# A change to a kernel

A Trainium2 kernel in raw Bass. Each change is traced through the code before it is run; then its result is given, and at the end why.

## The inputs

From the reference program:

~~~python
kernel_name = 'mk_gps_d1_gnn_r32_2ffeb4'
~~~

The reference program's inputs, by name, type and shape:

~~~text
x: float32 [512, 1024]
src: int32 [8192]
dst: int32 [8192]
L0_gnn_W_hh: float32 [2048, 1024]
L0_gnn_b_hh: float32 [1024]
L0_gnn_W_oo: float32 [2048, 1024]
L0_gnn_b_oo: float32 [1024]
L0_gnn_W_ho: float32 [2048, 1024]
L0_gnn_b_ho: float32 [1024]
L0_gnn_W_a: float32 [1024, 1]
L0_gnn_b_a: float32 [1]
L0_gnn_W_hn: float32 [2048, 1024]
L0_gnn_b_hn: float32 [1024]
L0_gnn_W_on: float32 [2048, 1024]
L0_gnn_b_on: float32 [1024]
L0_mix_w_qkv: float32 [1024, 3072]
L0_mix_b_qkv: float32 [3072]
L0_mix_w_proj: float32 [1024, 1024]
L0_mix_b_proj: float32 [1024]
L0_ffn_ln1_g: float32 [1024]
L0_ffn_ln1_b: float32 [1024]
L0_ffn_w1: float32 [128, 1024]
L0_ffn_b1: float32 [128]
L0_ffn_ln2_g: float32 [128]
L0_ffn_ln2_b: float32 [128]
L0_ffn_w2: float32 [1024, 128]
L0_ffn_b2: float32 [1024]
~~~

## The kernel

This version passes the check below. Parts that the changes do not touch are left out, as marked.

~~~python
import numpy as np
import concourse.bass as bass
from concourse import mybir
F32 = mybir.dt.float32
F32R = mybir.dt.float32r
BF16 = mybir.dt.bfloat16
FP16 = mybir.dt.float16
I32 = mybir.dt.int32
U32 = mybir.dt.uint32
ALU = mybir.AluOpType
ACT = mybir.ActivationFunctionType
AX = mybir.AxisListType
RMAX = bass.bass_isa.ReduceOp.max
RADD = bass.bass_isa.ReduceOp.add
P = 128
N = 512
D = 1024
H = 128
HEADS = 16
HD = D // HEADS
MT = N // P
KT = D // P
CW = 512
HALF = KT * CW // 2
E = 8192
ET = E // P
# ... lines 27 to 32 stand in the diff
TABLES = 8
(HHT0, HHB0, HHT1, HHB1, K0, HN0, V0, HN1, K1, V1, Q0, Q1, ON0, ON1, PR0, PR1,
 BON0, BON1, BHN0, BHN1) = range(TABLES, TABLES + 20)
CHUNKS = TABLES + 20
BIASED = [c for c in range(TABLES) if c % 4 < 2] + [HHT0, HHT1, K0, HN0, V0, HN1, K1, V1, ON0, ON1, PR0, PR1]
# ... lines 38 to 42 left out
ROWS.update({c: [0, 1] for c in HH})
FIRST = {}
_n = 0
# ... lines 46 to 58 stand in the diff
                                     (3, "r1"), (3, "r2"), (2, "r3"), (3, "r3"))]
USES = [("k", a, j) for a in range(2) for j in range(4)] + [("q", 0, j) for j in range(4)] + \
# ... lines 61 to 64 left out
def build(nc, x, src, dst, wt, bias_rows, bq, w_a, b_a, ln1_g, ln1_b, w1, b1, ln2_g, ln2_b, w2, b2, out):
# ... lines 66 to 71 left out
    def region(nbytes):
        at = place[0]
        place[0] += (nbytes + 31) // 32 * 32
        assert place[0] <= 229344, place[0]
        return at
    def sb(name, shape, dt, at=None):
# ... lines 78 to 84 stand in the diff
    bhn1 = sb("bhn1", [P, 2, HALF], F32, at_w_hi)
    w_lo = sb("w_lo", [P, 2, KT * CW], F32R)
    at_b = region(16384 + 64)
# ... lines 88 to 100 left out
    at_edge = region(4096 + 2048)
    wa_bc = sb("wa_bc", [P, D], F32, at_edge)
    other = sb("other_node", [P, 2, N], BF16, at_edge + 4096)
# ... lines 104 to 110 stand in the diff
    y2 = [sb(f"y2_{m}", [P, H], F32, at_stage + 1024 * m + 512) for m in range(MT)]
    at_big = region(32768)
# ... lines 113 to 118 stand in the diff
    hbuf = sb("hbuf", [P, MT, D], F32, at_big + 16384)
# ... lines 120 to 125 stand in the diff
    oT_hi = [sb(f"oT_hi{k}", [P, N], F32R, (at_b + 8192, at_big + SLOTS * 4096)[k // 4] + 2048 * (k % 4))
             for k in range(KT)]
    oT_lo = [sb(f"oT_lo{k}", [P, N], F32R, (at_q, at_b)[k // 4] + 2048 * (k % 4)) for k in range(KT)]
# ... lines 129 to 134 stand in the diff
    b2_bc = sb("b2_bc", [P, D], F32, at_kv)
    b1_bc = sb("b1_bc", [P, H], F32, at_kv + 4096)
    g2_bc = sb("g2_bc", [P, H], F32, at_kv + 4608)
# ... lines 138 to 143 left out
    b_hl = sb("b_hl", [P, 2, CW], F32R, at_bhl)
    at_run = region(4096)
# ... lines 146 to 153 stand in the diff
    sel8 = sb("sel8", [P, 4, P], F32R, at_bhl)
    z0 = sb("z0", [P, KT, P], F32, at_bhl)
    rz_hl = sb("rz_hl", [P, N], F32R, at_bhl + 2048)
    ident = sb("ident", [P, P], F32)
    ident16 = sb("ident16", [P, P], BF16)
    ones_b = sb("ones_b", [64, P], F32R)
    ones_r = sb("ones_r", [P, P], F32R)
    zeros = sb("zeros", [P, P], FP16)
    w1T = sb("w1T", [P, KT, H], BF16)
# ... lines 163 to 180 stand in the diff
    nhalf = sb("nhalf", [P, MT], F32)
# ... lines 182 to 186 left out
    wmean = sb("wmean", [P, 2], F32)
# ... lines 188 to 194 stand in the diff
    small_loaded = sem("small_loaded")
# ... lines 196 to 200 left out
    idx_ready = sem("idx_ready")
# ... lines 202 to 204 left out
    xn_stored = sem("xn_stored")
    xT_psum = sem("xT_psum")
    xT_hi_done = sem("xT_hi_done")
    xT_lo_done = sem("xT_lo_done")
# ... lines 209 to 222 left out
    wtot_done = sem("wtot_done")
# ... lines 224 to 230 stand in the diff
    edge_mask = sem("edge_mask")
    edge_max = sem("edge_max")
# ... lines 233 to 244 left out
    mx_gathered = sem("mx_gathered")
    ex_asked = sem("ex_asked")
    ex_done = sem("ex_done")
# ... lines 248 to 258 stand in the diff
    bhn1_loaded = sem("bhn1_loaded")
# ... lines 260 to 263 left out
    x_added = sem("x_added")
# ... lines 265 to 278 left out
    q2T_done = sem("q2T_done")
# ... lines 280 to 286 stand in the diff
    qT = (qT0, qT1)
# ... lines 288 to 294 stand in the diff
        return t[:, 4 * g:4 * g + 4, m * P:(m + 1) * P]
# ... lines 296 to 303 left out
    bank_of, bank_free, last = {}, {}, {}
# ... lines 305 to 416 left out
    def _(pool):
        pool.memset(ident[:, :], 0.0).then_inc(pool_step, 1)
        pool.memset(ident16[:, :], 0.0).then_inc(pool_step, 1)
# ... lines 420 to 422 left out
        pool.wait_ge(pool_step, 2)
        pool.affine_select(out=ident[:, :], in_=ident[:, :], compare_op=ALU.not_equal, fill=1.0,
                           base=0, pattern=[[-1, P]], channel_multiplier=1).then_inc(consts_ready, 1)
# ... lines 426 to 431 stand in the diff
                pool.wait_ge(consts_ready, 5)
            sel_v = sel8[row:row + 8, :, :].rearrange("r j (g e) -> r j g e", g=2)
            pool.affine_select(out=sel_v, in_=sel_v, compare_op=ALU.not_equal, fill=1.0,
                               base=0, pattern=[[-2, 4], [-1, 2], [0, HD]], channel_multiplier=1).then_inc(consts_ready, 1)
        pool.wait_ge(consts_ready, 6)
        for m in range(MT):
            pool.wait_ge(rstd_asked, m + 1)
# ... lines 439 to 497 stand in the diff
                n = MT * int(c == PR1) + i
                pool.wait_ge(evac_done, evac_no(c, i) + HEAD)
                pool.wait_ge(x_part_loaded, 16 * MT * (1 + int(c == PR1)))
                s = (stored_no(c) + i) % 2
                pool.tensor_tensor(stage[:, s, :], stage[:, s, :], x_part[:, i, :], ALU.add).then_inc(x_added, 1)
        for k in range(KT):
            pool.wait_ge(xn_hi_done, k + 1)
            pool.tensor_tensor(xn_lo[k][:, :, :], xn_raw[:, :, k * P:(k + 1) * P], f32(xn_hi[k][:, :, :]), ALU.subtract).then_inc(xn_lo_done, 1)
# ... lines 506 to 517 left out
    def _(act):
# ... lines 519 to 525 left out
        def step(ins):
            steps[0] += 1
            ins.then_inc(act_step, 1)
            act.wait_ge(act_step, steps[0])
# ... lines 530 to 538 left out
        def split_chunk(c):
            split_hi(16 * (c + 1), FIRST[c - 1] + HEAD, c % 2, (bias_no(c), bias_no(c) % 2) if c in BIASED else None)
# ... lines 541 to 635 left out
        def exponents(n, a, b):
            act.wait_ge(ex_asked, n)
            act.activation(ex[:, a:b], ex[:, a:b], ACT.Exp).then_inc(ex_done, 1)
        exponents(1, 0, T_EARLY)
# ... lines 640 to 654 stand in the diff
        def gelu(j):
# ... lines 656 to 658 left out
        def copy_q2T(j):
            act.wait_ge(q2T_psum, j + 1)
            act.activation(q2T[ORDER[j]][:, :], bank[6][:, 0:P // 2].bitcast(BF16), ACT.Copy).then_inc(q2T_done, 1)
# ... lines 662 to 674 left out
    def _(dve):
        steps = [0]
        asked = [0]
        def step(ins):
            steps[0] += 1
            ins.then_inc(dve_step, 1)
            dve.wait_ge(dve_step, steps[0])
        def ask(ins):
            asked[0] += 1
# ... lines 684 to 692 stand in the diff
        dve.memset(run[:, :], NEG).then_inc(dve_step, 1)
# ... lines 694 to 713 left out
        def split_lo(hi_count, slot, bias=None):
# ... lines 715 to 718 left out
            for h in range(2):
                dve.wait_ge(w_hi_done, hi_count + h)
                dve.tensor_tensor(w_lo[:, slot, h * HALF:(h + 1) * HALF], raw[:, h, :],
                                  f32(w_hi[:, slot, h * HALF:(h + 1) * HALF]), ALU.subtract).then_inc(w_lo_done, 1)
        def split_chunk(c):
            split_lo(2 * c + 1, c % 2, (bias_no(c), bias_no(c) % 2) if c in BIASED else None)
        def lo_half(h):
            dve.wait_ge(w_hi_done, h + 1)
            dve.tensor_tensor(w_lo[:, 0, h * HALF:(h + 1) * HALF], raw[:, h, :],
                              f32(w_hi[:, 0, h * HALF:(h + 1) * HALF]), ALU.subtract).then_inc(w_lo_done, 1)
        def transposed_lo(m):
# ... lines 730 to 735 stand in the diff
        lo_half(0)
# ... lines 737 to 740 left out
        dve.tensor_tensor(b_hl[32:64, 0, :], b_raw[32:64, :], f32(b_hl[32:64, 0, :]), ALU.subtract).then_inc(bias_lo_done, 1)
# ... lines 742 to 747 left out
        split_chunk(1)
# ... lines 749 to 778 stand in the diff
                dve.wait_ge(dst_added[s], 16 * ((t + u) // SLOTS + 1))
# ... lines 780 to 793 stand in the diff
        next_pair = [0]
# ... lines 795 to 805 left out
        def split_feat(side):
            dest, hi = ((feat_src_lo, feat_src_hi), (feat_dst_lo, feat_dst_hi))[side]
            for b in range(4):
                dve.wait_ge(feat_hi_done, 4 * side + b + 1)
                two = (slice(None), slice(2 * b, 2 * b + 2), slice(None))
                dve.tensor_tensor(dest[two].rearrange("p k e -> p (k e)"), bank[4 + b][:, :],
                                  f32(hi[two]).rearrange("p k e -> p (k e)"), ALU.subtract).then_inc(feat_lo_done, 1)
        def hh_logits(half, i):
            c = (HHB0, HHB1)[half]
            dve.wait_ge(prod_ready, FIRST[c] + i + 1 + HEAD)
            dve.scalar_tensor_tensor(out=other[:, i, :], in0=bank[bank_of[c, i]][:, :], scalar=0.0,
                                     in1=wa_bc[:, half * CW:(half + 1) * CW], op0=ALU.max, op1=ALU.mult,
                                     accum_out=logit_hh[:, half, i:i + 1]).then_inc(hh_read, 1)
# ... lines 819 to 825 stand in the diff
                take_max(t)
# ... lines 827 to 849 left out
        def invert_den(a):
# ... lines 851 to 856 left out
            dve.tensor_tensor(rz_hl[96:104, :], rz, f32(rz_hl[64:72, :]), ALU.subtract).then_inc(rz_done, 1)
        def take_maxima(first, end):
# ... lines 859 to 871 stand in the diff
            if c == HHT0:
# ... lines 873 to 894 left out
            if c in MAXIMA:
                take_maxima(*MAXIMA[c])
# ... lines 897 to 925 stand in the diff
            for part in range(2):
                a = h * HALF + part * HALF // 2
                ins = dve.tensor_tensor(w_lo[:, BON1 % 2, a:a + HALF // 2], raw[:, h, part * HALF // 2:(part + 1) * HALF // 2],
                                        f32(w_hi[:, BON1 % 2, a:a + HALF // 2]), ALU.subtract)
                if part:
# ... lines 931 to 951 stand in the diff
            for c in range(2):
                q = 2 * j + c
                cols = slice(c * CW, (c + 1) * CW)
                dve.wait_ge(prod_ready, FIRST[BON0] + q + 1 + HEAD)
                dve.tensor_tensor(top[:, m, cols], bank[q % 3][:, :], top[:, m, cols], ALU.add).then_inc(bot_evac, 1)
# ... lines 957 to 1056 left out
    def _(pe):
# ... lines 1058 to 1068 left out
        def split_product(dest, pairs, start, stop):
            last = None
            for i, (lh, ll, rh, rl) in enumerate(pairs):
                last_one = stop and i == len(pairs) - 1
                pe.matmul(dest, lh, rh, start=start and i == 0, stop=False)
                pe.matmul(dest, lh, rl, start=False, stop=False)
                last = pe.matmul(dest, ll, rh, start=False, stop=last_one)
            return last
        def rows_product(b, slot, m, lhs_hi, lhs_lo, bias_slot=None, start=True, stop=True, each_k=None, bias_last=False):
            if bias_slot is not None and not bias_last:
                pe.matmul(bank[b][:, :], ones_b[:, :], b_hl[0:64, bias_slot, :], start=True, stop=False)
            for k in range(KT):
# ... lines 1081 to 1084 left out
                last = split_product(bank[b][:, :], [pair], start and (bias_slot is None or bias_last) and k == 0,
                                     stop and not bias_last and k == KT - 1)
            if bias_last:
                pe.wait_ge(bias_lo_done, 1)
                last = pe.matmul(bank[b][:, :], ones_b[:, :], b_hl[0:64, bias_slot, :], start=False, stop=True)
# ... lines 1090 to 1095 stand in the diff
                for u in range(2):
                    ins = pe.transpose(bank[4 + k // 2][:, (k % 2) * E_HH + u * P:(k % 2) * E_HH + (u + 1) * P],
                                       feat_raw[:, side, u, k * P:(k + 1) * P], ident[:, :])
            ins.then_inc(feat_psum, 1)
        def wait_split(c, i, also=None):
            def at(k):
# ... lines 1102 to 1106 left out
        def wait_first(m, k):
            if k == 4 and m < MT - 1:
                transpose_rows(m + 1)
            if k % 4 == 0:
# ... lines 1111 to 1118 stand in the diff
                    pe.wait_ge(evac_done, i * 16 + (4 * cc + m + 1))
                    rows_product(m, cc % 2, m, *xT, cc if cc < 2 else None,
                                 each_k=(lambda k: wait_first(m, k)) if i == cc == 0 else wait_split(4 * i + cc, m),
                                 bias_last=i == cc == m == 0).then_inc(prod_ready, 1)
# ... lines 1123 to 1176 left out
        for c in range(TABLES, BON0):
# ... lines 1178 to 1206 left out
            if c == V1:
                kv_product(1)
# ... lines 1209 to 1237 stand in the diff
                last = pe.transpose(bank[4][:, :].bitcast(BF16)[:, k * P:(k + 1) * P], q8[m][:, k * P:(k + 1) * P], ident16[:, :])
            last.then_inc(qT_psum, 1)
# ... lines 1240 to 1242 left out
            for k in range(KT):
                last = pe.matmul(bank[5][:, 0:H], q8T[m][:, k, :], w1T[:, k, :], start=k == 0, stop=k == KT - 1)
# ... lines 1245 to 1303 left out
    for kind in ("ho", "oo"):
# ... lines 1305 to 1317 left out
    rows = []
    for kind in ("ho", "oo"):
# ... lines 1320 to 1352 left out
~~~

## The check

Each version is built for the chip and then run in the instruction-level simulator with its race detector on. The run must end, and the outputs must be finite and agree with the reference within bounds. A version can fail by a data race, a semaphore race, a deadlock, NaN or inf, wrong values, a read of memory that it has not written, or a refusal by the build. The simulator fills memory that was never written with NaN and refuses most reads of bytes that still belong to an earlier tile. The race detector takes semaphore waits and drains, with what follows from them, as order. Queue order serves between TensorE's matmuls and transposes, except in the row-tile case below; on another engine it does not order a compute instruction's write after an earlier compute instruction's read, whatever the distance. It also counts as data races, when nothing orders them, two engines on one PSUM bank and 32-partition quadrant, reads included; two matmuls from different row tiles of one tiling mode into one bank and quadrant; and two Pool instructions in which different Q7 cores both read or both write the same 16 partitions, the cores being counted from each operand's start partition. A wait on an engine's compute instruction covers its earlier compute instructions. Most reads of SBUF or PSUM bytes last written under another tensor's name are refused, padding included.

## Change 1, to the kernel above

~~~diff
--- before.py
+++ after.py
@@ -27,6 +27,13 @@
 E_HH, E_OO = 256, 1280
 T_HO = (E - E_HH - E_OO) // P
 T_OO = E_OO // P
+T_RAW = T_HO + T_OO
+NB = N // P
+S_HO = T_HO + NB - 1
+S_OO = T_OO + NB - 1
+T_GATHERED = S_HO + S_OO
+UT = T_GATHERED + E_HH // P
+PLACE = 13
 LN_EPS = 1e-5
 ROUND = 12582912.0
 NEG = -3.0e38
@@ -46,13 +53,12 @@
 for _c in range(CHUNKS):
     FIRST[_c] = _n
     _n += len(ROWS[_c])
-T_GATHERED = T_HO + T_OO
-PAIRS = {4: 2, 5: 2, 6: 2, 7: 2, HHT0: 1, HHT1: 1, K0: 2, V0: 3, HN1: 1, K1: 3, V1: 3, Q0: 2, Q1: 3, ON0: 3, ON1: 1}
+PAIRS = {4: 2, 5: 3, 6: 2, 7: 3, HHT0: 1, HHT1: 1, K0: 3, V0: 3, HN1: 1, K1: 3, V1: 3, Q0: 2, Q1: 3, ON0: 3, ON1: 1}
 assert sum(PAIRS.values()) * 2 == T_GATHERED
-MAXIMA = {PR0: (0, 16), PR1: (16, 32)}
-T_EARLY = 32
+MAXIMA = {PR0: (0, 18), PR1: (18, 36)}
+T_EARLY = 36
 SLOTS = 6
-ROUND_TILES = 2 * SLOTS
+LOADED = 4
 HEAD = 4
 ORDER = [1, 2, 3, 0]
 POWERS = [(ORDER[j], r) for j, r in ((0, "r1"), (0, "r2"), (1, "r1"), (1, "r2"), (0, "r3"), (2, "r1"), (2, "r2"), (1, "r3"),
@@ -78,7 +84,9 @@
         size = int(np.prod(shape[1:])) * mybir.dt.size(dt)
         return nc.alloc_sbuf_tensor_at(name, shape, dt, offset=region(size) if at is None else at)
     xT_hi = sb("xT_hi", [P, KT, N], F32R)
-    xT_lo = sb("xT_lo", [P, KT, N], F32R)
+    at_xT_lo = region(KT * N * 4)
+    xT_lo = sb("xT_lo", [P, KT, N], F32R, at_xT_lo)
+    A_raw = sb("A_raw", [P, NB, N], F32, at_xT_lo)
     raw = sb("w_raw", [P, 2, HALF], F32)
     at_w_hi = region(2 * KT * CW * 4)
     w_hi = sb("w_hi", [P, 2, KT * CW], F32R, at_w_hi)
@@ -104,7 +112,6 @@
     hot_src = sb("hot_src", [P, 2, N], FP16, at_edge)
     hot_hi = sb("hot_hi", [P, 2, N], FP16, at_edge + 2048)
     hot_lo = sb("hot_lo", [P, 2, N], FP16, at_edge + 4096)
-    z_scaled_T = sb("z_scaled_T", [P, 2, N], F32, at_edge)
     at_stage = region(4096)
     stage = sb("stage", [P, 2, CW], F32, at_stage)
     y1 = [sb(f"y1_{m}", [P, H], F32, at_stage + 1024 * m) for m in range(MT)]
@@ -113,6 +120,9 @@
     x_in = sb("x_in", [P, MT, D], F32, at_big)
     xn = sb("xn", [P, MT, D], F32, at_big + 16384)
     rows_sum = sb("gathered_rows", [P, SLOTS, D], F32, at_big)
+    hot_place = sb("hot_place", [P, T_RAW, P], FP16, at_big)
+    ho_values = sb("ho_values", [P, T_HO, 2, S_HO], FP16, at_big + 16384)
+    oo_values = sb("oo_values", [P, T_OO, 2, S_OO], FP16, at_big + 16384 + 11456)
     xn_hi = [sb(f"xn_hi{k}", [P, MT, P], F32R, at_big + 4096 * k) for k in range(KT)]
     xn_lo = [sb(f"xn_lo{k}", [P, MT, P], F32R, at_big + 4096 * k + 2048) for k in range(KT)]
     x2 = sb("x2", [P, MT, D], F32, at_big)
@@ -120,6 +130,24 @@
     at_q = region(8192)
     feat_src_hi = sb("feat_src_hi", [P, KT, E_HH], F32R, at_q)
     qT0 = sb("qT0", [P, 4, N], F32, at_q)
+    above = sb("above", [P, 3, ET], F32, at_q)
+    in_block = sb("in_block", [P, NB, T_RAW], F32, at_q + 768)
+    counted = sb("counted", [P, NB, T_RAW], F32, at_q + 1760)
+    placed = sb("placed", [P, NB, T_RAW], F32, at_q + 2752)
+    position = sb("position", [P, T_RAW], F32, at_q + 3744)
+    tile_no = sb("tile_no", [P, T_RAW], F32, at_q + 4000)
+    place_no = sb("place_no", [P, T_RAW], F32, at_q + 4256)
+    dst_1 = sb("dst_1", [P, T_RAW], F32, at_q + 4512)
+    seg_ends = sb("seg_ends", [P, 2 * NB + 1], F32, at_q + 4768)
+    seg_offset = sb("seg_offset", [P, 2 * NB], F32, at_q + 4832)
+    seg_tiles = sb("seg_tiles", [P, 2 * NB], F32, at_q + 4864)
+    first_tile = sb("first_tile", [P, NB, 2], F32, at_q + 4896)
+    seg_rows = sb("seg_rows", [P, 2 * NB], FP16, at_q + 4928)
+    same_tile = sb("same_tile", [P, PLACE, S_HO], FP16, at_q + 4960)
+    dst_sorted = sb("dst_sorted", [P, T_GATHERED], F32, at_q + 6400)
+    block_f = sb("block_f", [P, T_GATHERED], F32, at_q + 6688)
+    src_raw = sb("src_raw", [P, ET], F32, at_q + 6976)
+    dst_raw = sb("dst_raw", [P, ET], F32, at_q + 7232)
     AT_hi = sb("AT_hi", [P, MT, N], F32R, at_q)
     g1_bc = sb("g1_bc", [P, D], F32, at_q)
     bb1_bc = sb("bb1_bc", [P, D], F32, at_q + 4096)
@@ -129,6 +157,8 @@
     at_kv = region(8192)
     feat_src_lo = sb("feat_src_lo", [P, KT, E_HH], F32R, at_kv)
     tmp = sb("tmp", [P, 2, N], F32, at_kv)
+    before16 = sb("before16", [P, P], FP16, at_kv)
+    ones16 = sb("ones16", [P, P], FP16, at_kv + 256)
     x_part = sb("x_part", [P, MT, CW], F32, at_kv)
     kvb = sb("kvb", [P, KT, P], F32, at_kv + 4096)
     AT_lo = sb("AT_lo", [P, MT, N], F32R, at_kv)
@@ -146,8 +176,6 @@
     run = sb("running_max", [P, N], F32, at_run)
     m_bc = sb("max_bc", [P, N], F32, at_run + 2048)
     thrown_away = sb("thrown_away", [P, 2, N], BF16, at_run)
-    den_tmp = sb("den_tmp", [P, N], F32, at_run)
-    rden = sb("rden", [P, N], F32, at_run + 2048)
     iota = sb("iota", [P, N], FP16)
     ks8 = sb("ks8", [P, KT * 8], F32)
     rz = sb("rz", [P, N], F32, at_braw)[64:72, :]
@@ -163,18 +191,20 @@
     w2T = sb("w2T", [P, D], BF16)
     src_i = sb("src_i", [P, ET], I32)
     dst_i = sb("dst_i", [P, ET], I32)
-    src_f = sb("src_f", [P, ET], F32)
-    dst_f = sb("dst_f", [P, ET], F32)
-    src_row = sb("src_row", [P, ET], I32)
-    dst_row = sb("dst_row", [P, ET], I32)
-    idx_now = sb("idx_now", [P, ROUND_TILES // 3, 2, 3], I32)
+    src_f = sb("src_f", [P, UT], F32)
+    dst_f = sb("dst_f", [P, UT], F32)
+    src_row = sb("src_row", [P, T_GATHERED], I32)
+    dst_row = sb("dst_row", [P, T_GATHERED], I32)
+    block_i = sb("block_i", [P, T_GATHERED], I32)
+    den = sb("den", [P, NB], F32)
+    rden = sb("rden", [P, NB], F32)
     logit_hh = sb("logit_hh", [P, 2, 2], F32)
-    logit = sb("logit", [P, ET], F32)
-    mx_e = sb("max_of_edge", [P, ET], F32)
-    ex = sb("ex", [P, ET], F32)
-    ex16 = sb("ex16", [P, ET], FP16)
-    ex_hi = sb("ex_hi", [P, ET], F32)
-    ex_lo = sb("ex_lo", [P, ET], F32)
+    logit = sb("logit", [P, UT], F32)
+    mx_e = sb("max_of_edge", [P, UT], F32)
+    ex = sb("ex", [P, UT], F32)
+    ex16 = sb("ex16", [P, UT], FP16)
+    ex_hi = sb("ex_hi", [P, UT], F32)
+    ex_lo = sb("ex_lo", [P, UT], F32)
     bq_sb = sb("bq_sb", [P, KT], F32)
     nbq = sb("nbq", [P, KT], F32)
     ba_sb = sb("ba_sb", [P, 1], F32)
@@ -188,7 +218,9 @@
     wscale = sb("wscale", [P, 2], F32)
     wback = sb("wback", [P, 2], F32)
     mv2 = sb("mv2", [P, MT, 2], F32)
-    bank = [nc.alloc_psum_tensor(f"bank{i}", [P, CW], F32) for i in range(8)]
+    bank_low = nc.alloc_psum_tensor("bank_low", [P, NB, CW], F32)
+    bank_high = nc.alloc_psum_tensor("bank_high", [P, NB, CW], F32)
+    bank = [t[:, i, :] for t in (bank_low, bank_high) for i in range(NB)]
     def sem(name):
         return nc.alloc_semaphore(name)
     x_loaded = [sem(f"x_loaded{m}") for m in range(MT)]
@@ -224,7 +256,10 @@
     wq_done = sem("wq_done")
     wqT_psum = sem("wqT_psum")
     wqT_done = sem("wqT_done")
-    idx_copied = sem("idx_copied")
+    seg_ready = sem("seg_ready")
+    seg_psum = sem("seg_psum")
+    place_ready = sem("place_ready")
+    place_psum = sem("place_psum")
     src_landed = [sem(f"src_landed{s}") for s in range(SLOTS)]
     dst_added = [sem(f"dst_added{s}") for s in range(SLOTS)]
     edge_dot = sem("edge_dot")
@@ -248,11 +283,12 @@
     hot_done = sem("hot_done")
     hot_used = sem("hot_used")
     A_psum = sem("A_psum")
+    A_copied = sem("A_copied")
+    A_scaled = sem("A_scaled")
+    AT_psum = sem("AT_psum")
     A_hi_done = sem("A_hi_done")
     A_lo_done = sem("A_lo_done")
-    den_psum = sem("den_psum")
     z_psum = sem("z_psum")
-    z_scaled = sem("z_scaled")
     z_hi_done = sem("z_hi_done")
     z_lo_done = sem("z_lo_done")
     z0_done = sem("z0_done")
@@ -280,7 +316,6 @@
     o_psum = sem("o_psum")
     o_done = sem("o_done")
     out_stored = sem("out_stored")
-    pool_turn = sem("pool_turn")
     dve_step = sem("dve_step")
     act_step = sem("act_step")
     pool_step = sem("pool_step")
@@ -288,7 +323,7 @@
     xT, feat_src, feat_dst = ([[t[:, k, :] for k in range(KT)] for t in pair]
                               for pair in ((xT_hi, xT_lo), (feat_src_hi, feat_src_lo), (feat_dst_hi, feat_dst_lo)))
     oT = [[t[:, :] for t in half] for half in (oT_hi, oT_lo)]
-    ZT = [z_scaled_T[:, k % 2, :] for k in range(KT)]
+    one_up = iota[:, 1:P + 1]
     def f32(ap):
         return ap.bitcast(F32)
     def piece(t, m, g):
@@ -426,6 +461,9 @@
         pool.affine_select(out=ident16[:, :], in_=ident16[:, :], compare_op=ALU.not_equal, fill=1.0,
                            base=0, pattern=[[-1, P]], channel_multiplier=1).then_inc(consts_ready, 1)
         pool.wait_ge(dve_consts, 1)
+        pool.affine_select(out=before16[:, :], in_=ones16[:, :], compare_op=ALU.is_gt, fill=0.0,
+                           base=0, pattern=[[1, P]], channel_multiplier=-1).then_inc(pool_step, 1)
+        pool.wait_ge(pool_step, 3)
         pool.wait_ge(consts_ready, 4)
         for n, row in enumerate((64, 96)):
             if n:
@@ -439,59 +477,38 @@
             pool.tensor_tensor(sm[:, 1, m:m + 1], sm[:, 0, m:m + 1], nhalf[:, 0:1], ALU.pow).then_inc(rstd_done, 1)
         pool.wait_ge(wsum_done, 2)
         pool.partition_all_reduce(wtot[:, :], wsum[:, :], P, RADD).then_inc(wtot_done, 1)
-        pool.wait_ge(idx_ready, 1)
+        pool.wait_ge(small_loaded, 16 * 5)
         pool.wait_ge(wq_done, 2)
         pool.wait_ge(xn_stored, 16 * MT)
         for side, index in enumerate((src_i, dst_i)):
             for u in range(2):
                 pool.indirect_dma_start(
                     feat_raw[:, side, u, :], None, xn_d.rearrange("m p d -> (m p) d"),
-                    bass.IndirectOffsetOnAxis(ap=index[:, T_GATHERED + u:T_GATHERED + u + 1].bitcast(U32), axis=0),
+                    bass.IndirectOffsetOnAxis(ap=index[:, T_RAW + u:T_RAW + u + 1].bitcast(U32), axis=0),
                 ).then_inc(feat_gathered, 16)
         for s in range(2):
             pool.wait_ge(stage_stored[s], 16 * (4 * MT // 2))
-        def gather(s, index, rows, landed, op=ALU.bypass):
+        def gather(t, index, landed, op=ALU.bypass):
+            s, rows = t % SLOTS, 2 * N if t < S_HO else 4 * N
             pool.indirect_dma_start(
                 rows_sum[:, s, :], None, table_d[0:rows, :],
-                bass.IndirectOffsetOnAxis(ap=index.bitcast(U32), axis=0), compute_op=op,
+                bass.IndirectOffsetOnAxis(ap=index[:, t:t + 1].bitcast(U32), axis=0), compute_op=op,
             ).then_inc(landed[s], 16)
-        def add_rows(s, count, index, rows):
-            pool.wait_ge(src_landed[s], count)
-            pool.sem_inc(pool_turn, 1)
-            gather(s, index, rows, dst_added, ALU.add)
         LAG = 2
-        def gather_round(i, first):
-            for u in range(ROUND_TILES):
-                b, v = divmod(u, 3)
-                t = i * ROUND_TILES + u
-                if v == 0:
-                    if not first:
-                        pool.wait_ge(edge_dot, i * ROUND_TILES + (3 * (b + 1) - ROUND_TILES + 8))
-                        pool.sem_inc(pool_turn, 1)
-                    pool.tensor_copy(idx_now[:, b, 0, :], src_row[:, bass.ds(t, 3)]).then_inc(idx_copied, 1)
-                    pool.tensor_copy(idx_now[:, b, 1, :], dst_row[:, bass.ds(t, 3)]).then_inc(idx_copied, 1)
-                    pool.wait_ge(idx_copied, i * (2 * ROUND_TILES // 3) + 2 * (b + 1))
-                    pool.sem_inc(pool_turn, 1)
-                pool.wait_ge(edge_dot, i * ROUND_TILES + (u + 1 - SLOTS + 8))
-                pool.sem_inc(pool_turn, 1)
-                gather(u % SLOTS, idx_now[:, b, 0, v:v + 1], 2 * N, src_landed)
-                if u >= LAG or not first:
-                    w = (u - LAG) % ROUND_TILES
-                    add_rows(w % SLOTS, i * 32 + (16 * ((u - LAG) // SLOTS + 1)), idx_now[:, w // 3, 1, w % 3:w % 3 + 1], 2 * N)
-        gather_round(0, True)
-        with pool.Fori(1, T_HO // ROUND_TILES) as i:
-            gather_round(i, False)
-        first = T_HO // ROUND_TILES * ROUND_TILES
-        for t in range(first, T_GATHERED + LAG):
-            if t == T_HO:
+        pool.wait_ge(idx_ready, 5)
+        for t in range(T_GATHERED + LAG):
+            if t == S_HO:
                 for s in range(2):
                     pool.wait_ge(stage_stored[s], 16 * (TABLES * MT // 2))
             if t < T_GATHERED:
-                pool.wait_ge(edge_dot, t + 1 - SLOTS + 8)
-                gather(t % SLOTS, src_row[:, t:t + 1], 2 * N if t < T_HO else 4 * N, src_landed)
-            t -= LAG
-            add_rows(t % SLOTS, 16 * (t // SLOTS + 1), dst_row[:, t:t + 1], 2 * N if t < T_HO else 4 * N)
-        pool.wait_ge(edge_max, ET)
+                if t >= SLOTS:
+                    pool.wait_ge(edge_dot, t + 1 - SLOTS)
+                gather(t, src_row, src_landed)
+            if t >= LAG:
+                u = t - LAG
+                pool.wait_ge(src_landed[u % SLOTS], 16 * (u // SLOTS + 1))
+                gather(u, dst_row, dst_added, ALU.add)
+        pool.wait_ge(edge_max, UT)
         pool.partition_all_reduce(m_bc[:, :], run[:, :], P, RMAX).then_inc(max_done, 1)
         for c in (PR0, PR1):
             for i in range(MT):
@@ -640,15 +657,18 @@
         act.wait_ge(xnr_loaded, 16 * MT)
         for k in range(KT):
             act.activation(xn_hi[k][:, :, :], xn_raw[:, :, k * P:(k + 1) * P], ACT.Copy).then_inc(xn_hi_done, 1)
-        exponents(2, T_EARLY, ET)
+        exponents(2, T_EARLY, UT)
         split_chunk(BON1)
         act.wait_ge(A_psum, 1)
+        for b in range(NB):
+            act.activation(A_raw[:, b, :], bank[4 + b][:, :], ACT.Copy, accum_out=den[:, b:b + 1]).then_inc(A_copied, 1)
         for s in range(MT):
-            act.activation(AT_hi[:, s, :], bank[4 + s][:, :], ACT.Copy).then_inc(A_hi_done, 1)
+            act.wait_ge(AT_psum, s + 1)
+            act.activation(AT_hi[:, s, :], bank[s][:, :], ACT.Copy).then_inc(A_hi_done, 1)
         for k in range(KT):
-            act.wait_ge(z_scaled, k + 1)
-            act.activation(xT_hi[:, k, :], ZT[k], ACT.Copy).then_inc(z_hi_done, 1)
-            act.activation(z0[:, k, :], ZT[k][:, 0:P], ACT.Copy).then_inc(z0_done, 1)
+            act.wait_ge(z_psum, k + 1)
+            act.activation(xT_hi[:, k, :], bank[4 + k % 4][:, :], ACT.Copy).then_inc(z_hi_done, 1)
+            act.activation(z0[:, k, :], bank[4 + k % 4][:, 0:P], ACT.Copy).then_inc(z0_done, 1)
         def copy_qT(j):
             act.wait_ge(qT_psum, j + 1)
             act.activation(q8T[ORDER[j]][:, :, :].rearrange("p k h -> p (k h)"), bank[4][:, :].bitcast(BF16), ACT.Copy).then_inc(qT_done, 1)
@@ -684,9 +704,11 @@
             ins.then_inc(rstd_asked, 1)
             return asked[0]
         dve.memset(f32(sel8[64:128, :, :]), 0.0)
+        dve.memset(ones16[:, :], 1.0)
+        dve.memset(first_tile[:, 0, 0:1], 0.0)
+        dve.memset(first_tile[:, 0, 1:2], float(S_HO))
+        dve.memset(seg_ends[:, 0:1], 0.0)
         dve.memset(b_raw[0:64, :], 0.0).then_inc(dve_consts, 1)
-        dve.sem_inc(edge_dot, 8)
-        dve.sem_inc(hot_used, 2)
         dve.memset(zeros[:, :], 0.0)
         dve.memset(f32(ones_r[:, :]), 1.0)
         dve.memset(f32(ones_b[:, :]), 0.0).then_inc(dve_step, 1)
@@ -730,6 +752,80 @@
             for g in range(2):
                 dve.wait_ge(xT_hi_done, 2 * m + g + 1)
                 dve.tensor_tensor(piece(xT_lo, m, g), piece_psum(m, g), f32(piece(xT_hi, m, g)), ALU.subtract).then_inc(xT_lo_done, 1)
+        def count_segments():
+            dve.tensor_copy(src_f[:, T_GATHERED:UT], src_raw[:, T_RAW:ET])
+            dve.tensor_copy(dst_f[:, T_GATHERED:UT], dst_raw[:, T_RAW:ET])
+            dve.tensor_scalar(dst_1[:, :], dst_raw[:, 0:T_RAW], 1.0, None, ALU.add)
+            for b in range(1, NB):
+                last = dve.tensor_scalar(above[:, b - 1, :], dst_raw[:, :], float(b * P), None, ALU.is_ge)
+            step(last)
+            dve.tensor_scalar(in_block[:, 0, :], above[:, 0, 0:T_RAW], -1.0, 1.0, ALU.mult, ALU.add)
+            for b in range(1, NB - 1):
+                dve.tensor_tensor(in_block[:, b, :], above[:, b - 1, 0:T_RAW], above[:, b, 0:T_RAW], ALU.subtract)
+            step(dve.tensor_copy(in_block[:, NB - 1, :], above[:, NB - 2, 0:T_RAW]))
+            flat = in_block[:, :, :].rearrange("p b t -> p (b t)")
+            step(dve.tensor_tensor_scan(counted[:, :, :].rearrange("p b t -> p (b t)"), flat, flat, 0.0, ALU.add, ALU.max))
+            ends = seg_ends[:, 1:2 * NB + 1].rearrange("p (b k) -> p b k", k=2)
+            for k, last in enumerate((T_HO - 1, T_RAW - 1)):
+                ins = dve.tensor_copy(ends[:, :, k], counted[:, :, last])
+            step(ins)
+            dve.tensor_tensor(seg_rows[:, :], seg_ends[:, 1:2 * NB + 1], seg_ends[:, 0:2 * NB], ALU.subtract).then_inc(seg_ready, 1)
+        def place_edges():
+            dve.wait_ge(seg_psum, 1)
+            step(dve.tensor_scalar(seg_tiles[:, :], bank[7][:, 2 * NB:4 * NB], 1.0 / P, 63.5 / P, ALU.mult, ALU.add))
+            step(dve.tensor_scalar(seg_tiles[:, :], seg_tiles[:, :], ROUND, None, ALU.add))
+            step(dve.tensor_scalar(seg_tiles[:, :], seg_tiles[:, :], ROUND, None, ALU.subtract))
+            for b in range(1, NB):
+                step(dve.tensor_tensor(first_tile[:, b, :], first_tile[:, b - 1, :], seg_tiles[:, 2 * b - 2:2 * b], ALU.add))
+            firsts = first_tile[:, :, :].rearrange("p b k -> p (b k)")
+            step(dve.scalar_tensor_tensor(out=seg_offset[:, :], in0=firsts, scalar=float(P), in1=bank[7][:, 0:2 * NB], op0=ALU.mult, op1=ALU.add))
+            step(dve.tensor_tensor(seg_offset[:, :], seg_offset[:, :], seg_ends[:, 0:2 * NB], ALU.subtract))
+            for b in range(NB):
+                for k, cols in enumerate((slice(0, T_HO), slice(T_HO, T_RAW))):
+                    last = dve.scalar_tensor_tensor(out=placed[:, b, cols], in0=counted[:, b, cols], scalar=seg_offset[:, 2 * b + k:2 * b + k + 1],
+                                                    in1=in_block[:, b, cols], op0=ALU.add, op1=ALU.mult)
+            step(last)
+            dve.tensor_tensor(placed[:, 0, :], placed[:, 0, :], placed[:, 1, :], ALU.add)
+            step(dve.tensor_tensor(placed[:, 2, :], placed[:, 2, :], placed[:, 3, :], ALU.add))
+            step(dve.tensor_tensor(position[:, :], placed[:, 0, :], placed[:, 2, :], ALU.add))
+            step(dve.tensor_scalar(tile_no[:, :], position[:, :], 1.0 / P, -64.5 / P, ALU.mult, ALU.add))
+            step(dve.tensor_scalar(tile_no[:, :], tile_no[:, :], ROUND, None, ALU.add))
+            step(dve.tensor_scalar(tile_no[:, :], tile_no[:, :], ROUND, None, ALU.subtract))
+            step(dve.scalar_tensor_tensor(out=place_no[:, :], in0=tile_no[:, :], scalar=-float(P), in1=position[:, :], op0=ALU.mult, op1=ALU.add))
+        def spread(ap, n, w):
+            return ap.unsqueeze(2).broadcast_to([P, n, w])
+        def along(ap, n, w):
+            return ap.unsqueeze(1).broadcast_to([P, n, w])
+        def place_rows(t, n):
+            cols = slice(t, t + n)
+            first, w, values = (0, S_HO, ho_values[:, cols]) if t < T_HO else (S_HO, S_OO, oo_values[:, t - T_HO:t - T_HO + n])
+            same = same_tile[:, 0:n, 0:w]
+            dve.tensor_tensor(hot_place[:, cols, :], along(one_up, n, P), spread(place_no[:, cols], n, P), ALU.is_equal).then_inc(place_ready, 1)
+            step(dve.tensor_tensor(same, along(iota[:, first:first + w], n, w), spread(tile_no[:, cols], n, w), ALU.is_equal))
+            dve.tensor_tensor(values[:, :, 0, :], same, spread(src_raw[:, cols], n, w), ALU.mult).then_inc(place_ready, 1)
+            dve.tensor_tensor(values[:, :, 1, :], same, spread(dst_1[:, cols], n, w), ALU.mult).then_inc(place_ready, 1)
+            dve.wait_ge(place_ready, 3 * (t // PLACE + 1))
+        def read_places():
+            for k, (first, w) in enumerate(((0, S_HO), (S_HO, S_OO))):
+                for b in range(1, NB):
+                    edge = first_tile[:, b, k:k + 1]
+                    if b == 1:
+                        ins = dve.tensor_scalar(block_f[:, first:first + w], iota[:, first:first + w], edge, None, ALU.is_ge)
+                    else:
+                        ins = dve.scalar_tensor_tensor(out=block_f[:, first:first + w], in0=iota[:, first:first + w], scalar=edge,
+                                                       in1=block_f[:, first:first + w], op0=ALU.is_ge, op1=ALU.add)
+                    step(ins)
+            dve.tensor_copy(block_i[:, :], block_f[:, :]).then_inc(idx_ready, 1)
+            dve.wait_ge(place_psum, 1)
+            for k, (first, w) in enumerate(((0, S_HO), (S_HO, S_OO))):
+                cols, at = slice(first, first + w), 2 * first
+                dve.tensor_copy(src_f[:, cols], bank[6][:, at:at + w])
+                dve.tensor_scalar(src_row[:, cols], bank[6][:, at:at + w], float(2 * k * N), None, ALU.add).then_inc(idx_ready, 1)
+                step(dve.tensor_scalar(dst_sorted[:, cols], bank[6][:, at + w:at + 2 * w], 1.0, None, ALU.mult))
+                dve.tensor_scalar(dst_row[:, cols], dst_sorted[:, cols], 1.0, float((2 * k + 1) * N - 1), ALU.max, ALU.add).then_inc(idx_ready, 1)
+            dve.scalar_tensor_tensor(out=dst_f[:, 0:T_GATHERED], in0=block_f[:, :], scalar=-float(P), in1=dst_sorted[:, :],
+                                     op0=ALU.mult, op1=ALU.add).then_inc(idx_ready, 1)
+            dve.wait_ge(idx_ready, 6)
         statistics(0)
         normalise(0)
         statistics(1)
@@ -749,30 +845,42 @@
         transposed_lo(3)
         dve.wait_ge(small_loaded, 16 * 5)
         dve.tensor_scalar(nbq[:, :], bq_sb[:, :], -1.0, None, ALU.mult).then_inc(dve_consts, 1)
-        dve.tensor_copy(src_f[:, :], src_i[:, :])
-        step(dve.tensor_copy(dst_f[:, :], dst_i[:, :]))
-        for kind, (a, b) in enumerate(((0, T_HO), (T_HO, T_HO + T_OO), (T_HO + T_OO, ET))):
-            dve.tensor_scalar(src_row[:, a:b], src_f[:, a:b], float(2 * kind * N), None, ALU.add)
-            last = dve.tensor_scalar(dst_row[:, a:b], dst_f[:, a:b], float((2 * kind + 1) * N), None, ALU.add)
-        last.then_inc(idx_ready, 1)
+        dve.tensor_copy(src_raw[:, :], src_i[:, :])
+        step(dve.tensor_copy(dst_raw[:, :], dst_i[:, :]))
+        count_segments()
         dve.wait_ge(w12_loaded, 32)
         w2_flat = w2_raw[:, :, :].rearrange("p k h -> p (k h)")
         for n, w in enumerate((w1_raw[:, :], w2_flat)):
             dve.tensor_reduce(wsum[:, n:n + 1], w, AX.X, ALU.add, apply_absolute_value=True).then_inc(wsum_done, 1)
         split_chunk(2)
+        dve.wait_ge(xn_stored, 16 * MT)
+        place_edges()
         dve.wait_ge(wtot_done, 1)
         step(dve.tensor_scalar(wmean[:, :], wtot[:, :], 1.0 / (H * D), 1e-5, ALU.mult, ALU.max))
         step(dve.reciprocal(wscale[:, :], wmean[:, :]))
         step(dve.tensor_scalar(wback[:, :], wmean[:, :], 1.0 / 127.0, None, ALU.mult))
+        for t in range(0, 2 * PLACE, PLACE):
+            place_rows(t, PLACE)
+        split_chunk(3)
+        for t in range(2 * PLACE, T_HO, PLACE):
+            place_rows(t, PLACE)
+        place_rows(T_HO, T_OO)
         for n, (w, dest) in enumerate(((w1_raw[:, :], w1T[:, :, :].rearrange("p k h -> p (k h)")), (w2_flat, w2T[:, :]))):
             step(dve.tensor_scalar(wq_tmp[:, :], w, wscale[:, n:n + 1], ROUND, ALU.mult, ALU.add))
             step(dve.tensor_scalar(wq_tmp[:, :], wq_tmp[:, :], ROUND + 1.0, ROUND - 1.0, ALU.min, ALU.max))
             ins = dve.tensor_scalar(dest, wq_tmp[:, :], ROUND, None, ALU.subtract)
             ins.then_inc(wq_done, 1)
             dve.wait_ge(wq_done, n + 1)
-        split_chunk(3)
         split_chunk(4)
+        read_places()
+        block_of = {}
+        def load_blocks(t):
+            cols = block_i[0:1, t:t + LOADED]
+            _, values = nc.values_load_multi_w_load_instructions(cols, engines=[mybir.EngineType.DVE], min_val=0, max_val=NB - 1)
+            block_of.update(zip(range(t, t + LOADED), values))
         def edge_pair(t):
+            if t % LOADED == 0:
+                load_blocks(t)
             for u in range(2):
                 s = (t + u) % SLOTS
                 mask_others(t + u)
@@ -780,14 +888,19 @@
                 dve.scalar_tensor_tensor(out=rows_sum[:, s, :], in0=rows_sum[:, s, :], scalar=0.0, in1=wa_bc[:, :], op0=ALU.max, op1=ALU.mult,
                                          accum_out=logit[:, t + u:t + u + 1]).then_inc(edge_dot, 1)
             for u in range(2):
-                dve.wait_ge(edge_dot, t + u + 9)
+                dve.wait_ge(edge_dot, t + u + 1)
                 take_max(t + u)
         def mask_others(t):
-            dve.tensor_scalar(other[:, t % 2, :], iota[:, :], dst_f[:, t:t + 1], NEG, ALU.not_equal, ALU.mult).then_inc(edge_mask, 1)
+            w, nodes = (P, one_up) if t < T_GATHERED else (N, iota[:, :])
+            dve.tensor_scalar(other[:, t % 2, 0:w], nodes, dst_f[:, t:t + 1], NEG, ALU.not_equal, ALU.mult).then_inc(edge_mask, 1)
         def take_max(t):
             k = order_of_max[0] = order_of_max[0] + 1
             dve.wait_ge(edge_mask, k)
-            dve.scalar_tensor_tensor(out=run[:, :], in0=other[:, t % 2, :], scalar=logit[:, t:t + 1], in1=run[:, :],
+            w = P if t < T_GATHERED else N
+            best = run[:, :]
+            if t < T_GATHERED:
+                best = run[:, :].rearrange("p (b n) -> p b n", n=P)[:, bass.ds(block_of[t], 1), :].rearrange("p b n -> p (b n)")
+            dve.scalar_tensor_tensor(out=best, in0=other[:, t % 2, 0:w], scalar=logit[:, t:t + 1], in1=best,
                                      op0=ALU.add, op1=ALU.max).then_inc(edge_max, 1)
             dve.wait_ge(edge_max, k)
         order_of_max = [0]
@@ -819,7 +932,7 @@
             dve.wait_ge(hh_read, 2 * half + i + 1)
         def finish_hh():
             dve.wait_ge(hh_read, 4)
-            step(dve.tensor_tensor(logit[:, T_GATHERED:ET], logit_hh[:, 0, :], logit_hh[:, 1, :], ALU.add))
+            step(dve.tensor_tensor(logit[:, T_GATHERED:UT], logit_hh[:, 0, :], logit_hh[:, 1, :], ALU.add))
             for t in (T_GATHERED, T_GATHERED + 1):
                 mask_others(t)
             for t in (T_GATHERED, T_GATHERED + 1):
@@ -859,13 +972,18 @@
             if first == 0:
                 dve.wait_ge(max_done, 1)
                 dve.sem_inc(mx_gathered, 2)
-            with dve.Fori(first // 4, end // 4) as i:
-                for u in range(4):
-                    take_maximum(i * 4 + u, other[:, u % 2, :])
+            for t in range(first, end):
+                take_maximum(t, other[:, t % 2, :])
         def take_maximum(t, thrown_away):
+            w, nodes, best = N, iota[:, :], m_bc[:, :]
+            if t < T_GATHERED:
+                if t % LOADED == 0:
+                    load_blocks(t)
+                w, nodes = P, one_up
+                best = m_bc[:, :].rearrange("p (b n) -> p b n", n=P)[:, bass.ds(block_of[t], 1), :].rearrange("p b n -> p (b n)")
             dve.wait_ge(mx_gathered, t + 1)
-            dve.scalar_tensor_tensor(out=thrown_away, in0=iota[:, :], scalar=dst_f[:, bass.ds(t, 1)], in1=m_bc[:, :],
-                                     op0=ALU.is_equal, op1=ALU.mult, accum_out=mx_e[:, bass.ds(t, 1)]).then_inc(mx_gathered, 1)
+            dve.scalar_tensor_tensor(out=thrown_away[:, 0:w], in0=nodes, scalar=dst_f[:, t:t + 1], in1=best,
+                                     op0=ALU.is_equal, op1=ALU.mult, accum_out=mx_e[:, t:t + 1]).then_inc(mx_gathered, 1)
         for c in range(TABLES, PR1 + 1):
             split_chunk(c + 1)
             work = []
@@ -897,29 +1015,29 @@
         def exponents(a, b):
             cols = slice(a, b)
             dve.wait_ge(mx_gathered, b + 2)
-            step(dve.tensor_scalar(logit[:, cols], logit[:, cols], ba_sb[:, 0:1], None, ALU.add))
             step(dve.tensor_scalar(mx_e[:, cols], mx_e[:, cols], ba_sb[:, 0:1], None, ALU.add))
-            dve.tensor_tensor(ex[:, cols], logit[:, cols], mx_e[:, cols], ALU.subtract).then_inc(ex_asked, 1)
+            step(dve.scalar_tensor_tensor(out=ex[:, cols], in0=logit[:, cols], scalar=ba_sb[:, 0:1], in1=mx_e[:, cols], op0=ALU.add, op1=ALU.subtract))
+            dve.tensor_scalar(ex[:, cols], ex[:, cols], 0.0, None, ALU.min).then_inc(ex_asked, 1)
             dve.wait_ge(ex_done, 1 if a == 0 else 2)
             step(dve.tensor_copy(ex16[:, cols], ex[:, cols]))
             step(dve.tensor_copy(ex_hi[:, cols], ex16[:, cols]))
             step(dve.tensor_tensor(ex_lo[:, cols], ex[:, cols], ex_hi[:, cols], ALU.subtract))
         def hot_rows(t, s):
-            dve.wait_ge(hot_used, t + 1)
-            dve.tensor_scalar(hot_src[:, s, :], iota[:, :], src_f[:, bass.ds(t, 1)], None, ALU.is_equal).then_inc(hot_done, 1)
-            dve.tensor_scalar(hot_hi[:, s, :], iota[:, :], dst_f[:, bass.ds(t, 1)], ex_hi[:, bass.ds(t, 1)], ALU.is_equal, ALU.mult).then_inc(hot_done, 1)
-            dve.tensor_scalar(hot_lo[:, s, :], iota[:, :], dst_f[:, bass.ds(t, 1)], ex_lo[:, bass.ds(t, 1)], ALU.is_equal, ALU.mult).then_inc(hot_done, 1)
+            if t >= 2:
+                dve.wait_ge(hot_used, t - 1)
+            w, nodes = (P, one_up) if t < T_GATHERED else (N, iota[:, :])
+            dve.tensor_scalar(hot_src[:, s, :], iota[:, :], src_f[:, t:t + 1], None, ALU.is_equal).then_inc(hot_done, 1)
+            dve.tensor_scalar(hot_hi[:, s, 0:w], nodes, dst_f[:, t:t + 1], ex_hi[:, t:t + 1], ALU.is_equal, ALU.mult).then_inc(hot_done, 1)
+            dve.tensor_scalar(hot_lo[:, s, 0:w], nodes, dst_f[:, t:t + 1], ex_lo[:, t:t + 1], ALU.is_equal, ALU.mult).then_inc(hot_done, 1)
         def hot_tiles(first, end):
-            with dve.Fori(first // 2, end // 2) as i:
-                for s in range(2):
-                    hot_rows(i * 2 + s, s)
+            for t in range(first, end):
+                hot_rows(t, t % 2)
         exponents(0, T_EARLY)
-        late = ET - T_EARLY
-        with dve.Fori(0, late // 2) as i:
-            for s in range(2):
-                hot_rows(i * 2 + s, s)
-                take_maximum(i * 2 + (T_EARLY + s), thrown_away[:, s, :])
-        exponents(T_EARLY, ET)
+        late = UT - T_EARLY
+        for t in range(late):
+            hot_rows(t, t % 2)
+            take_maximum(T_EARLY + t, thrown_away[:, t % 2, :])
+        exponents(T_EARLY, UT)
         hot_tiles(late, late + 4)
         for h in range(2):
             dve.wait_ge(w_hi_done, 2 * BON1 + h + 1)
@@ -931,21 +1049,19 @@
                     ins.then_inc(w_lo_done, 1)
                 n = 2 * h + part + 1
                 hot_tiles(late + 4 * n, late + 4 * n + 4)
-        hot_tiles(late + 20, ET)
+        hot_tiles(late + 20, UT)
+        for b in range(NB):
+            dve.wait_ge(A_copied, b + 1)
+            step(dve.tensor_scalar(rden[:, b:b + 1], den[:, b:b + 1], 1e-30, None, ALU.max))
+            step(dve.reciprocal(rden[:, b:b + 1], rden[:, b:b + 1]))
+            dve.tensor_scalar(A_raw[:, b, :], A_raw[:, b, :], rden[:, b:b + 1], None, ALU.mult).then_inc(A_scaled, 1)
+        dve.wait_ge(x_added, 2 * MT)
         for s in range(MT):
             dve.wait_ge(A_hi_done, s + 1)
-            dve.tensor_tensor(AT_lo[:, s, :], bank[4 + s][:, :], f32(AT_hi[:, s, :]), ALU.subtract).then_inc(A_lo_done, 1)
-        dve.wait_ge(den_psum, 1)
-        step(dve.tensor_scalar(den_tmp[:, :], bank[0][:, :], 1e-30, None, ALU.max))
-        step(dve.reciprocal(rden[:, :], den_tmp[:, :]))
+            dve.tensor_tensor(AT_lo[:, s, :], bank[s][:, :], f32(AT_hi[:, s, :]), ALU.subtract).then_inc(A_lo_done, 1)
         for k in range(KT):
-            dve.wait_ge(z_psum, k + 1)
-            if k >= 2:
-                dve.wait_ge(z_lo_done, k - 1)
-                dve.wait_ge(z0_done, k - 1)
-            dve.tensor_tensor(ZT[k], bank[1 + k % 3][:, :], rden[:, :], ALU.mult).then_inc(z_scaled, 1)
             dve.wait_ge(z_hi_done, k + 1)
-            dve.tensor_tensor(xT_lo[:, k, :], ZT[k], f32(xT_hi[:, k, :]), ALU.subtract).then_inc(z_lo_done, 1)
+            dve.tensor_tensor(xT_lo[:, k, :], bank[4 + k % 4][:, :], f32(xT_hi[:, k, :]), ALU.subtract).then_inc(z_lo_done, 1)
         dve.wait_ge(top_loaded, 16 * MT)
         def finish_rows(j):
             m = ORDER[j]
@@ -1090,6 +1206,8 @@
             return last
         def transpose_feat(side):
             pe.wait_ge(feat_gathered, 64)
+            if not side:
+                pe.wait_ge(idx_ready, 6)
             if side:
                 pe.wait_ge(feat_lo_done, 4)
             for k in range(KT):
@@ -1111,8 +1229,25 @@
                 pe.wait_ge(xT_lo_done, 2 * m + k // 4 + 1)
                 if m == 0:
                     pe.wait_ge(w_lo_done, k // 4 + 1)
+        def count_rows():
+            pe.wait_ge(pool_step, 3)
+            pe.wait_ge(seg_ready, 1)
+            pe.wait_ge(xT_lo_done, 2 * MT)
+            pe.matmul(bank[7][:, 0:2 * NB], before16[:, :], seg_rows[:, :], start=True, stop=True)
+            pe.matmul(bank[7][:, 2 * NB:4 * NB], ones16[:, :], seg_rows[:, :], start=True, stop=True).then_inc(seg_psum, 1)
+        def sort_edges():
+            pe.wait_ge(place_ready, 3 * (T_HO // PLACE + 1))
+            for t in range(T_RAW):
+                values = ho_values[:, t] if t < T_HO else oo_values[:, t - T_HO]
+                out = bank[6][:, 0:2 * S_HO] if t < T_HO else bank[6][:, 2 * S_HO:2 * T_GATHERED]
+                last = pe.matmul(out, hot_place[:, t, :], values.rearrange("p v t -> p (v t)"), start=t in (0, T_HO), stop=t in (T_HO - 1, T_RAW - 1))
+            last.then_inc(place_psum, 1)
         def four_tables(i):
             for cc in range(4):
+                if i == 0 and cc == 1:
+                    count_rows()
+                if i == 0 and cc == 3:
+                    sort_edges()
                 if cc < 2 and (i, cc) != (0, 0):
                     pe.wait_ge(bias_lo_done, i * 2 + (cc + 1))
                 for m in range(MT):
@@ -1209,29 +1344,42 @@
         pe.wait_ge(tmp_used, use_of("z", 1, 3) + 1)
         for s in range(MT):
             pe.matmul(bank[4 + s][:, :], zeros[:, :], iota[:, :], start=True, stop=True)
-        with pe.Fori(0, ET // 2) as i:
-            for u in range(2):
-                pe.wait_ge(hot_done, i * 6 + 3 * (u + 1))
-                for s in range(MT):
-                    pe.matmul(bank[4 + s][:, :], hot_src[:, u, s * P:(s + 1) * P], hot_hi[:, u, :], start=False, stop=True, skip_group_check=True)
-                    last = pe.matmul(bank[4 + s][:, :], hot_src[:, u, s * P:(s + 1) * P], hot_lo[:, u, :], start=False, stop=True, skip_group_check=True)
-                last.then_inc(hot_used, 1)
+        for t in range(T_GATHERED):
+            if t % LOADED == 0:
+                cols = block_i[0:1, t:t + LOADED]
+                _, block_of = nc.values_load_multi_w_load_instructions(cols, engines=[mybir.EngineType.PE], min_val=0, max_val=NB - 1)
+            out = bank_high[:, bass.ds(block_of[t % LOADED], 1), :].rearrange("p b n -> p (b n)")
+            pe.wait_ge(hot_done, 3 * (t + 1))
+            pe.matmul(out, hot_hi[:, t % 2, 0:P], hot_src[:, t % 2, :], start=False, stop=True, skip_group_check=True)
+            pe.matmul(out, hot_lo[:, t % 2, 0:P], hot_src[:, t % 2, :], start=False, stop=True, skip_group_check=True).then_inc(hot_used, 1)
+        for t in range(T_GATHERED, UT):
+            pe.wait_ge(hot_done, 3 * (t + 1))
+            for b in range(NB):
+                pe.matmul(bank[4 + b], hot_hi[:, t % 2, b * P:(b + 1) * P], hot_src[:, t % 2, :], start=False, stop=True, skip_group_check=True)
+                last = pe.matmul(bank[4 + b], hot_lo[:, t % 2, b * P:(b + 1) * P], hot_src[:, t % 2, :], start=False, stop=True, skip_group_check=True)
+            last.then_inc(hot_used, 1)
         pe.matmul(bank[7][:, :], zeros[:, :], iota[:, :], start=False, stop=True, skip_group_check=True).then_inc(A_psum, 1)
         pe.wait_ge(evac_done, evac_no(PR1, 3) + HEAD)
-        for s in range(MT):
-            pe.wait_ge(A_lo_done, s + 1)
-            pe.matmul(bank[0][:, :], ones_r[:, :], AT_hi[:, s, :], start=s == 0, stop=False)
-            last = pe.matmul(bank[0][:, :], ones_r[:, :], AT_lo[:, s, :], start=False, stop=s == MT - 1)
-        last.then_inc(den_psum, 1)
+        for b in range(NB):
+            pe.wait_ge(A_scaled, b + 1)
+            for s in range(MT):
+                last = pe.transpose(bank[s][:, b * P:(b + 1) * P], A_raw[:, b, s * P:(s + 1) * P], ident[:, :])
+                if b == NB - 1:
+                    last.then_inc(AT_psum, 1)
+        pe.wait_ge(A_lo_done, MT)
         for k in range(KT):
-            if k >= 3:
-                pe.wait_ge(z_scaled, k - 2)
+            if k >= 4:
+                pe.wait_ge(z_lo_done, k - 3)
+                pe.wait_ge(z0_done, k - 3)
             pe.wait_ge(xn_lo_done, k + 1)
             pairs = [(xn_hi[k][:, s, :], xn_lo[k][:, s, :], AT_hi[:, s, :], AT_lo[:, s, :]) for s in range(MT)]
-            split_product(bank[1 + k % 3][:, :], pairs, True, True).then_inc(z_psum, 1)
+            split_product(bank[4 + k % 4][:, :], pairs, True, True).then_inc(z_psum, 1)
         def up(j):
             m = ORDER[j]
             pe.wait_ge(q_ready, j + 1)
+            if j == 0:
+                pe.wait_ge(z_lo_done, KT)
+                pe.wait_ge(z0_done, KT)
             if j >= 1:
                 pe.wait_ge(qT_done, j)
             for k in range(KT):
~~~

### Trace

1. The hunks, in order.
- Constants: with `T_HO` = 6656/128 = 52 and `T_OO` = 10, `T_RAW` = 62, `S_HO` = 55, `S_OO` = 13, `T_GATHERED` = 68, `UT` = 70.
- `PAIRS`, `MAXIMA`, `T_EARLY` = 36, `LOADED` = 4.
- `A_raw` is laid over `xT_lo`, and `z_scaled_T` is removed.
- `hot_place`, `ho_values`, `oo_values` go in `at_big`; sort scratch in `at_q`; `before16`, `ones16` in `at_kv`.
- `den_tmp` and the wide `rden` go; edge tensors widen to 68 or 70 columns.
- PSUM becomes `bank_low` and `bank_high`; semaphores are swapped; `one_up` is added.
- Pool: builds `before16`; the gathers are unrolled and wait on `idx_ready` 5.
- ACT: copies A with `accum_out=den`, and reads z from `bank[4 + k % 4]`.
- DVE: memsets, `count_segments`, `place_edges`, `place_rows`, `read_places`, block-indexed maxima, unrolled hot rows, A scaling, z-lo from PSUM.
- PE: `count_rows`, `sort_edges`, dynamic A matmuls, transposes, z into banks 4 to 7, waits in `up`.

2. Constants and space. The `PAIRS` values 2+3+2+3+1+1+3+3+1+3+3+2+3+3+1 sum to 34, and 68 matches the assert. `hot_place` is 62·256 = 15872 bytes, under 16384. `ho_values` is 52·2·55·2 = 11440, under 11456. `same_tile` is 1430 bytes and ends at 6390, before 6400. `dst_raw` ends at 7488 of 8192. The overlays fit, and growth outside them is small.

3. Semaphore counts. `place_rows` runs at t = 0, 13, 26, 39, 52, three increments each, waiting for 3, 6, 9, 12, 15. PE waits for 3·(4+1) = 15. `read_places` raises `idx_ready` 1+2+2+1 = 6 times. Could Pool's wait for 5 be met by other increments? All come from DVE in a fixed order, and the fifth is the second `dst_row`. `edge_dot` loses its seed of 8 and both waits drop by 8: gather t = 6 waits for 1, the dot of tile 0 that frees slot 0. `hot_used` loses its seed of 2: t = 2 waits for 1, t = 69 for 68. These counts agree.

4. A cycle around `sort_edges`? PE at cc = 3 needs `place_ready` 15, which follows `split_chunk(3)`. ACT's split of chunk 3 waits for `FIRST[2] + HEAD` products, the end of chunk 1, which PE issues before. `place_edges` needs `seg_psum` from cc = 1, which precedes chunk 1. The chain runs forward only.

5. `hot_place` over `x_in`, the values over `xn`. DVE runs `dve.wait_ge(xn_stored, 16 * MT)` before `place_edges`, which covers the store of `xn`. PE's transposes lie behind the `transposed_lo(3)` chain. Pool's gathers into `rows_sum` wait on `idx_ready` 5, which follows `place_psum`. The region changes hands in order.

6. A phase. ACT reads `bank[4 + b]` after `A_psum`. DVE scales after `A_copied` b+1. PE transposes into banks 0 to 3 after `A_scaled`, with `AT_psum` raised only at b = 3. For s = 3, ACT reads `bank[0]` after `AT_psum` 1 while PE may still write banks 1 to 3, which are other banks. DVE reads `bank[s]` after `A_hi_done` s+1, when ACT has moved to `bank[s+1]`. `dve.wait_ge(x_added, 2 * MT)` frees `x_part` under `AT_lo`. No bank is shared at once here.

7. The z loop, ACT side. For each k:
`act.wait_ge(z_psum, k + 1)`
`act.activation(xT_hi[:, k, :], bank[4 + k % 4][:, :], ACT.Copy).then_inc(z_hi_done, 1)`
`act.activation(z0[:, k, :], bank[4 + k % 4][:, 0:P], ACT.Copy).then_inc(z0_done, 1)`
Both now read PSUM, all 128 partitions. Before the change both read `ZT[k]` in SBUF.

8. The z loop, DVE side. For each k:
`dve.wait_ge(z_hi_done, k + 1)`
`dve.tensor_tensor(xT_lo[:, k, :], bank[4 + k % 4][:, :], f32(xT_hi[:, k, :]), ALU.subtract)`
The old waits on `z_psum`, `z_lo_done` and `z0_done` left with the removed multiply. Is DVE's read of the bank ordered against ACT's second read of it?

9. By hand. At k = 0 PE fills bank 4 and `z_psum` is 1. ACT's first copy ends and `z_hi_done` is 1. DVE starts reading bank 4. ACT's next instruction, the `z0` copy, reads `bank[4][:, 0:128]` with no wait in front of it. DVE's wait covers the first copy and what precedes it, not the later one. ACT waits on no DVE semaphore between the two. At k = 3 the same pair meets on bank 7, at k = 4 on bank 4 again, at k = 7 on bank 7. Could `z0_done` close it? Its printed waiters are `pe.wait_ge(z0_done, k - 3)` and `pe.wait_ge(z0_done, KT)`, both on PE; they hold back PE's overwrite and do not order ACT against DVE. Both loop bodies are printed whole.

10. What that pair is. The Trainium skill, "PSUM — Partial Sum Buffer", states that two different engines on one bank and 32-partition quadrant collide, a ScalarE read against a VectorE read included, even on disjoint columns. The check counts this as a data race, reads included. ACT and DVE both cover all four quadrants of the bank. The pair is unordered on every schedule, first at k = 0 on bank 4.

11. Earlier same-engine hazards. In `place_rows`, `same` is rewritten at t = 13 after `place_ready` 3, which covers both reads. In `place_edges`, `placed[:, 0, :]` is covered by the step on the following add. `first_tile` and `seg_ends[:, 0:1]` memsets precede many steps. In `count_segments`, `seg_rows` follows `step(ins)`. In `read_places`, `block_i` and `dst_f` are covered by the wait for 6 before `load_blocks(0)`. PE loads `block_i` after `idx_ready` 6 in `transpose_feat(0)`. `before16` sits in `feat_src_lo`, written only after `feat_psum`. These close.

12. Banks 6 and 7 early. `count_rows` waits on `xT_lo_done` 8 before writing bank 7. `transpose_feat(0)` overwrites banks 4 to 7 after `idx_ready` 6, which covers DVE's reads of both. In `sort_edges` the second `start=True` at t = 52 clears the bits of bank 6 after the first group has ended, and the data stays; columns end at 136.

13. Build. The new operands are legal by memory: no GpSimd PSUM access, one PSUM input per DVE instruction, fp32 matmul outputs. The register loads of four values, repeated 17 times per pass, and the register-held PSUM output depend on the builder; the Trainium skill does not say whether they are refused. The code that loads `top` and `xn_raw` is left out.

14. Values. A segment with 128 rows gives 1+0.496, rounding to 1; 129 gives 2. Position 1 gives tile 0, place 1; position 128 gives 0.496, tile 0, place 128. Empty places carry dst 0, so `dst_f` ≤ 0 matches no `one_up` value, and the `min` with 0 keeps the exponent finite. The arithmetic looks sound.

15. Weighing. Counts, overlays and values close on printed lines. A refusal over registers is possible but rests on nothing printed. The fault that is certain is the unordered pair of step 9: ACT's `z0` copy and DVE's `xT_lo` subtraction reading one PSUM bank. The forecast is a data race, a bank conflict at k = 0 on bank 4.

Verdict before the run: it fails with a data race (chance of passing: 4 in 100).

### Result

The version failed with a data race.

~~~text
PsumBankConflict: PSUM bank conflict (core 0): DVE READ(bank_high) and the earlier Activation READ(bank_high) both use PSUM bank 4, partitions 0-31, and nothing orders them: the earlier instruction is Activation instruction #239 and engine DVE is only synchronized with Activation instructions through #238.
Prior Instruction I-1747 : ACT Activation out=[dt.float32@z0_180_set:[[1024, 128], [1, 128]]] in=[dt.float32@bank_high_set:[[2048, 128], [1, 128]], 0, 1, 0] func=ActivationFunctionType.Copy  update:S[z0_done]++1
Current Instruction I-5337 : DVE TensorTensor wait:S[z_hi_done]>=1 out=[dt.float32r@xT_lo_50_set:[[4096, 128], [1, 512]]] in=[dt.float32@bank_high_set:[[2048, 128], [1, 512]], dt.float32@xT_hi_49_set:[[4096, 128], [1, 512]]] op=AluOpType.subtract  update:S[z_lo_done]++1
~~~

## Trying a fix

Step 9 found this pair. Activation instruction #239 is the `z0` copy; DVE's `xT_lo` subtraction waits for `z_hi_done` 1, so DVE is synchronized only through #238, the `xT_hi` copy. Both reads meet on PSUM bank 4, partitions 0-31.

~~~diff
--- before.py
+++ after.py
@@ -1062,4 +1062,5 @@
         for k in range(KT):
             dve.wait_ge(z_hi_done, k + 1)
+            dve.wait_ge(z0_done, k + 1)
             dve.tensor_tensor(xT_lo[:, k, :], bank[4 + k % 4][:, :], f32(xT_hi[:, k, :]), ALU.subtract).then_inc(z_lo_done, 1)
         dve.wait_ge(top_loaded, 16 * MT)
~~~

ACT raises `z0_done` once per k, after its second read of the bank, so count k + 1 puts both ACT reads before DVE's read. ACT then moves to the next bank and reuses this one only after PE's waits for `z_lo_done` and `z0_done`. No cycle arises: `z0` waits only for `z_psum`. The AT loop has one ACT read per bank and needs nothing. The remaining risk is a hidden fault in later left-out code, or in the values. Chance of passing: 85 in 100.

The patched version passed the check.

The run confirms that one DVE wait for `z0_done` k + 1 closes the fault in the simulator, and the check finds no second fault behind it; the patched version was not run on a chip. The patch cures the fault with no more order than needed. It gives up only the overlap of DVE's subtraction with ACT's `z0` copy.

## Why change 1 failed

The check forbids two engines to use one bank and quadrant when nothing orders them, and the Trainium skill's page "PSUM — Partial Sum Buffer" forbids them to use it at the same time, read against read included in both. Before the change both copies and the subtraction read `ZT[k]` in SBUF, and of ACT and DVE only DVE's multiply read the bank.

A chip would likely give wrong results: by that page, overlapping reads raise the collision error and mostly return wrong data. Both reads are released by the end of the `xT_hi` copy, so overlap is likely (not run).

The trace in hindsight. Steps 8 and 9 decided it: they named the `xT_lo` subtraction, the `z0` copy, k = 0 and bank 4, as the message does.

Step 6 has one false statement: "For s = 3, ACT reads `bank[0]` after `AT_psum` 1". That read is s = 0; s = 3 reads `bank[3]` after `AT_psum` 4. Its conclusion holds.

Steps 4 and 5 rested in part on left-out lines (the bodies of `split_hi` and `transpose_rows`). The patched version passed, which settles step 13's doubt: the build accepts the register loads and the register-held PSUM output. It also bears out the counts, overlays and values in the simulator.

To carry over. When a change moves ScalarE and VectorE reads from an SBUF copy onto a PSUM bank, list every access to that bank and check that any two by different engines in one 32-partition quadrant are ordered, in either direction. A wait on an engine's earlier read does not cover its later read of the same bank.
